# A change to a kernel

A Trainium2 kernel in raw Bass. Each change is traced through the code before it is run; then its result is given, and at the end why.

## The inputs

From the reference program:

~~~python
kernel_name = 'mk_flamingo_gated_d2_seqx_r8_5d1c3a'
~~~

The reference program's inputs, by name, type and shape:

~~~text
x: float32 [64, 64, 256]
ctx_2048: float32 [64, 64, 256]
g_xattn: float32 [2]
g_ffn: float32 [2]
L0_xattn_Wq: float32 [256, 256]
L0_xattn_bq: float32 [256]
L0_xattn_Wk: float32 [256, 256]
L0_xattn_bk: float32 [256]
L0_xattn_Wv: float32 [256, 256]
L0_xattn_bv: float32 [256]
L0_xattn_Wo: float32 [256, 256]
L0_xattn_bo: float32 [256]
L0_ffn_gate_w: float32 [16, 256]
L0_ffn_gate_b: float32 [16]
L0_ffn_w1: float32 [16, 176, 256]
L0_ffn_b1: float32 [16, 176]
L0_ffn_w2: float32 [16, 256, 176]
L0_ffn_b2: float32 [16, 256]
L0_ffn_w3: float32 [16, 176, 256]
L0_ffn_b3: float32 [16, 176]
L0_ffn_ws1: float32 [352, 256]
L0_ffn_bs1: float32 [352]
L0_ffn_ws2: float32 [256, 352]
L0_ffn_bs2: float32 [256]
L0_ffn_ws3: float32 [352, 256]
L0_ffn_bs3: float32 [352]
L1_xattn_w: float32 [256]
L1_xattn_u: float32 [256]
L1_ffn_gate_weight: float32 [64, 256]
L1_ffn_gate_up_weights: float32 [64, 256, 192]
L1_ffn_down_weights: float32 [64, 96, 256]
~~~

## The kernel

This version passes the check below. Parts that the changes do not touch are left out, as marked.

~~~python
from contextlib import ExitStack
import concourse.bass as bass
from concourse import mybir
F32 = mybir.dt.float32
BF16 = mybir.dt.bfloat16
I32 = mybir.dt.int32
U32 = mybir.dt.uint32
ALU = mybir.AluOpType
ACT = mybir.ActivationFunctionType
AX = mybir.AxisListType.X
P = 128
D = 256
KC = D // P
NTOK = 64 * 64
NT = NTOK // P
GT = 4
GS = GT * P
NG = NTOK // GS
HEADS = 16
HD = D // HEADS
# ... lines 21 to 28 left out
HS = 352
HSP = [128, 128, 96]
CHOICES = 8
TD = 16
YB = 8
HB = 4
NB = TD // HB
WB = 8
CH1 = CHOICES + 1
# ... lines 38 to 43 stand in the diff
class Layer:
    def __init__(self, name, experts, top, hidden, chunks, bias):
        self.name, self.E, self.K, self.H, self.NC, self.bias = name, experts, top, hidden, chunks, bias
        self.MH = hidden // chunks
        self.tiles = -(-(NTOK * top // P + experts - 1) // TD) * TD
        self.up0 = 2 * KC * hidden
        self.W = self.up0 + chunks * D
        self.bits = (experts - 1).bit_length()
L0 = Layer("a", 16, 6, 176, 2, True)
L1 = Layer("b", 64, 8, 96, 1, False)
MT = max(L0.tiles, L1.tiles)
def flamingo(nc, x, ctxT, gates, wqkvT, bqkv, woT, bo, gate0T, gate0b, exp0, exp0b, sh1T, sh3T, sh2T, shb, bs2,
# ... lines 56 to 58 left out
    x_d = nc.dram_tensor("x_d", (P, NT * D), F32).ap()
    xs_d = {L.name: nc.dram_tensor(f"xs_{L.name}", (L.tiles * P, RW), F32).ap() for L in (L0, L1)}
    void_d = nc.dram_tensor("void_d", (VE * P, RW), F32).ap()
    y_d = {L.name: nc.dram_tensor(f"y_{L.name}", (NTOK * CHOICES + VE * P, D), F32).ap() for L in (L0, L1)}
    ctx = ExitStack()
    with ctx:
        names = {}
        def sb_in(stack):
            def sb(name, shape, dt=F32):
                names[name] = names.get(name, 0) + 1
                return stack.enter_context(nc.sbuf_tensor(f"{name}_{names[name]}", shape, dt))
            return sb
        def sem(name):
            return ctx.enter_context(nc.semaphore(name))
        sb = sb_in(ctx)
        big = NT * D * 4
        x_res = nc.alloc_sbuf_tensor_at("x_res", [P, NT, D], F32, offset=nc.sbuf_top - big)
        ident = sb("ident", [P, P])
        ones = sb("ones", [P, P])
        ones_h = sb("ones_h", [P, P], BF16)
        before = sb("before", [P, P], BF16)
        tgate = sb("tgate", [P, 4])
        stats = sb("stats", [P, NT, 6])
        mean = sb("mean", [P, NT])
        rstd = sb("rstd", [P, NT])
        mean_v = sb("mean_v", [P, NT])
        tmp_t = sb("tmp_t", [P, NT])
        slot_of = sb("slot_of", [P, NT, CHOICES], I32)
# ... lines 87 to 89 left out
        tail = sb("tail", [P, NT, CH1 + 1])
# ... lines 91 to 93 left out
        h_y = sb("h_y", [P, YB, D])
        e_xT = h_y[:].rearrange("p (s c a) d -> p s c (a d)", s=2, c=KC)
        ps = ctx.enter_context(nc.psum_tensor("ps", [P, 8, 512], F32))
# ... lines 97 to 119 left out
        def routing(s_, E):
            r = dict(
                p=s_("r_p", [P, GT, E]), by=s_("r_by", [P, GT, E]), hot=s_("r_hot", [P, GT, E]),
                ge=s_("r_ge", [P, GT, E]), s=s_("r_s", [P, GT, E]), m=s_("r_m", [P, GT, E], BF16),
                t1=s_("r_t1", [P, GT]), t2=s_("r_t2", [P, GT]), val=s_("r_val", [P, GT, CHOICES]),
                idx=s_("r_idx", [P, GT, CHOICES], U32), sl=s_("r_sl", [P, GT, CHOICES]), ie=s_("r_ie", [P, E]),
                cnt=[s_(f"r_cnt{i}", [P, E]) for i in range(2)], K=[s_(f"r_K{i}", [P, E]) for i in range(2)],
# ... lines 127 to 129 left out
                acc=s_("r_acc", [P, MT]), acc_h=s_("r_acc_h", [P, MT], BF16), fl=s_("r_fl", [P, MT]),
                word=s_("r_word", [1, MT // 4]))
            return r
        with ExitStack() as st:
            s_ = sb_in(st)
            s_("h_x", [P, NB, HB, RW])
            r_l = {"a": routing(s_, L0.E)}
            hot4 = s_("hot4", [P, GT, L0.K, L0.E])
            hot4p = s_("hot4p", [P, GT, L0.K, L0.E])
# ... lines 139 to 154 left out
            v_rows = s_("v_rows", [P, VE, RW])
            g0_end = nc.sbuf_base
        with ExitStack() as st:
            s_ = sb_in(st)
            s_("h_x", [P, NB, HB, RW])
# ... lines 160 to 162 left out
        with ExitStack() as st:
            s_ = sb_in(st)
            h_x = s_("h_x", [P, NB, HB, RW])
            h_ix = s_("h_ix", [P, NB * HB], I32)
            h_oh = s_("h_oh", [P, HB, CH1])
            h_mw = s_("h_mw", [P, HB, 2, CH1])
            h_sum = s_("h_sum", [P, NB, HB, 2])
            h_xT = s_("h_xT", [P, 2, KC, P])
            h_sg = s_("h_sg", [P, 2, L0.H])
            h_h = s_("h_h", [P, 2, L0.H])
# ... lines 173 to 178 stand in the diff
                w_all1 = s1("w_all1", [P, L1.E * L1.W])
                in_front = (nc.sbuf_top - big - w1_base) // (L1.W * 4)
            h_gu = s_("h_gu", [P, 2, 2 * L0.H])
            w_bias = s_("w_bias", [P, L0.E * 2 * L0.H])
            if nc.sbuf_base < g0_end:
                s_("gap", [P, (g0_end - nc.sbuf_base) // 4])
            w_all0 = s_("w_all0", [P, L0.E * L0.W])
            assert nc.sbuf_base <= nc.sbuf_top - big, (nc.sbuf_base, nc.sbuf_top - big)
        with ExitStack() as st:
            s_ = sb_in(st)
            s_("h_x", [P, NB, HB, RW])
# ... lines 190 to 201 left out
            w_max = s_("w_max", [P, GB, SEQ])
            w_p = s_("w_p", [P, KC, GB, SEQ + 1])
            w_q = s_("w_q", [P, KC, GB, SEQ + 1])
            w_n = s_("w_n", [P, KC, GB, SEQ])
            w_d = s_("w_d", [P, KC, GB, SEQ])
            w_m = s_("w_m", [P, GB, SEQ])
            w_y = s_("w_y", [P, KC, GB, SEQ])
            w_end = nc.sbuf_base
            k_a = s_("k_a", [P, 2, GT // 2, L0.K * D])
# ... lines 211 to 217 stand in the diff
        stage_done = sem("stage_done")
        spacer = sem("spacer")
        in_sem = sem("in_sem")
        in_count = [0]
        x_in = [sem(f"x_in{q}") for q in range(4)]
        const_ready = sem("const_ready")
        tanh_done = sem("tanh_done")
        var_ready = sem("var_ready")
        std_ready = sem("std_ready")
# ... lines 227 to 274 left out
        lay = {}
        for L in (L0, L1):
            n = L.name
            lay[n] = dict(
                row_st=[sem(f"row_st{n}{s}") for s in range(RS)],
                x_in=[sem(f"x_in{n}{s}") for s in range(NB)],
                ix_ready=sem(f"ix_ready{n}"),
                t_done=sem(f"t_done{n}"),
                t_ready=sem(f"t_ready{n}"),
                u_done=sem(f"u_done{n}"),
                b_done=sem(f"b_done{n}"),
                s_done=sem(f"s_done{n}"),
                h_done=sem(f"h_done{n}"),
                ht_done=sem(f"ht_done{n}"),
                ht_ready=sem(f"ht_ready{n}"),
# ... lines 290 to 298 stand in the diff
        wk_yt = sem("wk_yt")
        wk_yu = sem("wk_yu")
        wk_v = [sem(f"wk_v{s}") for s in range(2)]
        wk_vu = sem("wk_vu")
        wk_pad = sem("wk_pad")
        wk_in = sem("wk_in")
        wk_var = sem("wk_var")
        wk_std = sem("wk_std")
        wk_xn = sem("wk_xn")
# ... lines 308 to 312 left out
        w_in = sem("w_in")
        x_st = sem("x_st")
        out_st = sem("out_st")
        void_in = sem("void_in")
        void_st = sem("void_st")
        void1_st = sem("void1_st")
        block = ctx.enter_context(nc.Block())
        stages = ["A", "B", "G0", "H0", "M", "H1", "I1"]
        turn_bank = {"a": 2, "b": 4}
# ... lines 322 to 327 stand in the diff
        def end_stage(eng, name):
            n = stages.index(name) + 1
            eng.drain().then_inc(stage_done, 1)
            eng.wait_ge(stage_done, 5 * n)
        @block.sync
        def _(sp):
            def load(dst, src):
                sp.dma_start(dst, src).then_inc(in_sem, 16)
                in_count[0] += 1
# ... lines 337 to 339 left out
            for q in range(4):
                part = slice(q * NT // 4, (q + 1) * NT // 4)
                sp.dma_start(x_res[:, part, :], x_v[:, part, :]).then_inc(x_in[q], 16)
            load(a_w[:], wqkvT.rearrange("(a p) n -> p a n", p=P))
            load(a_b[:], bqkv)
            load(tgate[:], gates.partition_broadcast(P))
            ctx_v = ctxT.rearrange("(c p) (g n) -> g p c n", p=P, n=GS)
            def a_group(b, s):
                sp.wait_ge(proj_done, 12 * b + 6 * s + 6)
                sp.dma_start(a_ctx[:, s], ctx_v[bass.ds(2 * b + s, 1)].rearrange("a p c n -> (a p) c n"))\
                  .then_inc(ctx_in[s], 16)
            with sp.Fori(0, NG // 2) as b:
                for s in range(2):
                    a_group(b, s)
            end_stage(sp, "A")
            qk_v = qkv_d.rearrange("u j (h d) (t n) -> u j t d h n", h=HEADS, t=TB)
            v_v = qkv_d.rearrange("u j (g d) (t n) -> u j t g d n", g=HEADS, t=TB)
            def kq_load(g, s):
                for t in range(TB):
                    rows = slice(HD * t, HD * t + HD)
                    sp.dma_start(k_diag[s][rows, t], qk_v[bass.ds(g, 1), 0, t].rearrange("a d h n -> (a d) h n"))\
                      .then_inc(kq_in[s], 16)
                    sp.dma_start(q_pad[rows, s, HEADS:2 * HEADS],
                                 qk_v[bass.ds(g, 1), 2, t].rearrange("a d h n -> (a d) h n")).then_inc(kq_in[s], 16)
            def v_load(g):
                for t in range(TB):
                    sp.dma_start(v_diag[HEADS * t:HEADS * t + HEADS, t],
                                 v_v[bass.ds(g, 1), 1, t].rearrange("a g d n -> (a g) d n")).then_inc(v_in, 16)
# ... lines 368 to 376 left out
            with sp.Fori(1, NG // 2 - 1) as b:
# ... lines 378 to 385 left out
            end_stage(sp, "B")
# ... lines 387 to 405 left out
                    sp.dma_start(w_all0[:, e * L0.W:(e + 4) * L0.W].rearrange("p (e n) -> p e n", e=4),
                                 exp0[e:e + 4].rearrange("e p n -> p e n")).then_inc(w_in, 16)
            sp.wait_ge(front_free, 1)
            load(w_bias[:], exp0b.partition_broadcast(P))
            end_stage(sp, "G0")
            def weights1(part):
                e0, end = part
                while e0 < end:
                    e1 = min(e0 + WB, end)
# ... lines 415 to 454 stand in the diff
                    if g:
                        sp.wait_ge(k_done, 2 * g - 1 + h)
                    sp.dma_start(k_a[:, h], y_of[g, :, 2 * h:2 * h + 2, 0:L0.K * D]).then_inc(k_in[h], 16)
            def context_in(g):
                if g >= 2:
                    sp.wait_ge(wk_vu, g - 1)
                sp.dma_start(w_v[:, g % 2], ctx_v[g]).then_inc(wk_v[g % 2], 16)
            def residual_out(g):
                sp.wait_ge(wk_yu, g + 1)
                cols = slice(g * GT * D, (g + 1) * GT * D)
                sp.dma_start(x_d[:, cols], x_res[:].rearrange("p t d -> p (t d)")[:, cols]).then_inc(x_st, 16)
# ... lines 466 to 478 left out
                    context_in(g + 2)
            sp.wait_ge(k_done, 2 * NG)
            weights1(weight_parts[0])
            residual_out(NG - 1)
            weights1(weight_parts[1])
            sp.wait_ge(x_st, 16 * NG)
            sp.wait_ge(g_norm, 2 * NG)
            weights1(weight_parts[2])
# ... lines 487 to 499 stand in the diff
        @block.gpsimd
        def _(pool):
            pool.memset(ones[:], 1.0)
            pool.memset(ones_h[:], 1.0)
            voids = k_diag[0][:].rearrange("p t h n -> p (t h n)")[:, 0:VE * RW].rearrange("p (n c) -> p n c", c=RW)
            pool.memset(voids, 0.0)
            pool.memset(tail[:], 0.0)
            pool.drain()
            pool.affine_select(out=ident[:], in_=ones[:], pattern=[[-1, P]], compare_op=ALU.is_equal, fill=0.0,
# ... lines 509 to 511 left out
            def count(ap, pattern, base=0, step=0):
                pool.iota(ap, pattern=pattern, base=base, channel_multiplier=step,
                          allow_small_or_imprecise_dtypes=True)
            count(tile_no[:], [[1, MT]])
            count(lane[:], [[0, 1]], step=1)
            pool.memset(voids[:, :, D:D + CHOICES], -1.0)
            count(voids[:, :, RW - 1], [[P, VE]], base=NTOK * CHOICES, step=1)
# ... lines 519 to 521 left out
            count(tail[:, :, 1:CH1], [[P * CHOICES, NT], [1, CHOICES]], step=CHOICES)
# ... lines 523 to 528 left out
            end_stage(pool, "A")
            pool.wait_ge(tanh_done, 1)
            pool.wait_ge(bo_in, 16)
            pool.tensor_tensor(bo_row[:], bo_row[:], tgate[:, 0:1].to_broadcast([P, D]), ALU.mult)
            pool.drain()
            for t in range(0, NT, GT):
                pool.tensor_tensor(x_res[:, t:t + GT, :], x_res[:, t:t + GT, :],
                                   bo_row[:].unsqueeze(1).to_broadcast([P, GT, D]), ALU.add)
            end_stage(pool, "B")
# ... lines 538 to 540 left out
            def dispatch(L):
                q = lay[L.name]
                for g in range(NG):
                    pool.wait_ge(g_slot, done[L.name] + g + 1)
                    for j in range(GT):
                        for k in range(L.K):
                            pool.indirect_dma_start(
                                xs_d[L.name], bass.IndirectOffsetOnAxis(ap=slot_of[:, g * GT + j, k:k + 1], axis=0),
                                h_x[:, g % NB, j, :], None).then_inc(q["row_st"][g % NB], 16)
            def dispatched(L):
                for s in range(NB):
                    pool.wait_ge(lay[L.name]["row_st"][s], 16 * GT * L.K * (NG // NB))
            def experts(L):
                q = lay[L.name]
                def body(b):
                    for s in range(TD):
                        i = TD * b + s
                        pool.wait_ge(q["y_done"], i + YB + 1)
                        pool.sem_inc(spacer, 1)
                        pool.indirect_dma_start(
                            y_d[L.name], bass.IndirectOffsetOnAxis(ap=h_ix[:, s:s + 1], axis=0),
                            h_y[:, s % YB, :], None).then_inc(q["y_st"][s % YB], 16)
                for b in range(0, L.tiles // TD):
                    body(b)
                for s in range(YB):
                    pool.wait_ge(q["y_st"][s], 16 * (L.tiles // YB))
# ... lines 567 to 570 left out
            for e in range(L0.E):
                pool.indirect_dma_start(xs_d["a"], bass.IndirectOffsetOnAxis(ap=void_ix[:, e:e + 1], axis=0),
# ... lines 573 to 575 left out
            end_stage(pool, "G0")
            experts(L0)
            end_stage(pool, "H0")
# ... lines 579 to 588 left out
            end_stage(pool, "M")
            experts(L1)
            end_stage(pool, "H1")
            end_stage(pool, "I1")
        @block.tensor
        def _(pe):
            pe.sem_inc(tr_done, 2)
            pe.sem_inc(proj_done, 12)
            for L in (L0, L1):
                for name in ("t_done", "u_done", "ht_done", "d_done"):
                    pe.sem_inc(lay[L.name][name], 2)
            def transposes(n, s):
                pe.wait_ge(xn_ready, n + 1)
                pe.wait_ge(xT_ready, n + 1)
                for j in range(GT):
                    for c in range(KC):
                        m = pe.transpose(ps[:, c, j * P:(j + 1) * P], n_x[:, s, j, c * P:(c + 1) * P], ident[:])
# ... lines 606 to 608 left out
            with pe.Fori(0, NG // 2) as b:
                for s in range(2):
# ... lines 611 to 613 left out
                    for j in range(3 * KC):
# ... lines 615 to 617 left out
                        src = a_ctx if j < 2 * KC else a_xT
                        for c in range(KC):
                            m = pe.matmul(ps[:, 2 + j, :],
                                          a_w[:, (j // KC) * KC + c, (j % KC) * P:(j % KC) * P + P],
                                          src[:, s, c, :], start=(c == 0), stop=(c == KC - 1))
                        m.then_inc(proj_done, 1)
            end_stage(pe, "A")
# ... lines 625 to 638 left out
            def results_back(g):
                pe.wait_ge(o_done, g + 1)
                pe.wait_ge(ot_ready, g + 1)
                for c in range(BC):
                    m = pe.transpose(ps[:, 6 + c // 4, (c % 4) * P:(c % 4 + 1) * P],
                                     o_nm[:, c * P:(c + 1) * P], ident[:])
# ... lines 645 to 653 left out
            def exponentials_back(g, s):
                pe.wait_ge(exp_done, g + 1)
                for c in range(BC):
                    m = pe.transpose(ps[:, 2 + c // 4, (c % 4) * P:(c % 4 + 1) * P],
                                     probs[:, s, c * P:(c + 1) * P], ident[:])
# ... lines 659 to 665 left out
            with pe.Fori(1, NG // 2) as b:
# ... lines 667 to 675 left out
            end_stage(pe, "B")
# ... lines 677 to 686 left out
            def turned(L, g):
                pe.wait_ge(g_norm, done[L.name] + g + 1)
                for j in range(GT):
                    for c in range(KC):
                        m = pe.transpose(ps[:, turn_bank[L.name] + c, j * P:(j + 1) * P], h_x[:, g % NB, j, c * P:(c + 1) * P],
                                         ident[:])
# ... lines 693 to 700 left out
            def ranks(L, g):
                r_m = r_l[L.name]["m"]
                pe.wait_ge(g_hot, done[L.name] + g + 1)
                for j in range(GT):
                    part = ps[:, rank_bank[L.name], j * L.E:(j + 1) * L.E]
                    pe.matmul(part, before[:], r_m[:, j, :], start=True, stop=(j == 0))
                    for i in range(j):
                        pe.matmul(part, ones_h[:], r_m[:, i, :], start=False, stop=(i == j - 1))
# ... lines 709 to 753 left out
                    projected(g + 3)
                if g + 2 < NG:
                    logits(L0, g + 2, e_g0)
                if g + 1 < NG:
                    ranks(L0, g + 1)
                shared_down(g)
            experts_of_tiles(L0, 1)
            end_stage(pe, "G0")
            def experts(L, w_all):
# ... lines 763 to 773 stand in the diff
                    for c in range(KC):
                        m = pe.matmul(ps[:, 2 + s % 2, 0:2 * L.H], h_xT[:, s % 2, c, :],
                                      w_all[:, bass.ds(e * L.W + c * 2 * L.H, 2 * L.H)],
                                      start=(c == 0), stop=(c == KC - 1))
                    m.then_inc(q["u_done"], 1)
                def turn(i, s):
                    pe.wait_ge(q["h_done"], i + 3)
                    for j in range(L.NC):
                        m = pe.transpose(ps[0:h1, 4 + s % 2, j * P:(j + 1) * P],
                                         h_h[:, s % 2, j * h1:(j + 1) * h1], ident[:])
                    m.then_inc(q["ht_done"], 1)
                def down(i, s, e):
                    pe.wait_ge(q["ht_ready"], i + 3)
                    pe.wait_ge(q["y_done"], i + YB - 1)
                    for j in range(L.NC):
                        w = h1 + (1 if L.bias and j == 0 else 0)
                        m = pe.matmul(ps[:, 6 + s % 2, 0:D], h_hT[0:w, s % 2, j, :],
                                      w_all[0:w, bass.ds(e * L.W + L.up0 + j * D, D)],
# ... lines 792 to 819 left out
            end_stage(pe, "H0")
            def choices_summed(g):
                for h in range(2):
# ... lines 823 to 825 left out
                    for k in range(L0.K):
                        m = pe.matmul(ps[:, 2 + h, :], ident[:], k_a[:, h, :, k * D:(k + 1) * D],
                                      start=(k == 0), stop=(k == L0.K - 1))
                    m.then_inc(k_done, 1)
            def keys_turned(g):
                pe.wait_ge(wk_xn, g + 1)
                for j in range(GT):
                    for c in range(KC):
                        m = pe.transpose(ps[:, 4 + c, j * P:(j + 1) * P], w_n1[:, j, c * P:(c + 1) * P], ident[:])
                m.then_inc(wk_tr, 1)
            def states_back(g):
# ... lines 837 to 839 left out
                for j in range(GT):
                    for c in range(KC):
                        m = pe.transpose(ps[:, j // 2, (j % 2) * D + c * P:(j % 2) * D + c * P + P],
                                         w_y[:, c].rearrange("p b t -> p (b t)")[:, j * P:(j + 1) * P], ident[:])
# ... lines 844 to 859 left out
            end_stage(pe, "M")
            experts(L1, w_all1)
            end_stage(pe, "H1")
            end_stage(pe, "I1")
        @block.scalar
        def _(act):
            act.sem_inc(xT_ready, 1)
            act.sem_inc(proj_out, 6)
            act.sem_inc(ot_ready, 1)
            for s in range(2):
                act.sem_inc(qkv_st[s], 16)
                act.sem_inc(o_st[s], 16)
            for L in (L0, L1):
                act.sem_inc(lay[L.name]["t_ready"], 2)
                act.sem_inc(lay[L.name]["ht_ready"], 2)
# ... lines 875 to 878 left out
            act.activation(tgate[:], tgate[:], ACT.Tanh).then_inc(tanh_done, 1)
            std(1)
            qkv_v = qkv_d.rearrange("u j (c p) n -> u p (j c) n", p=P)
            with act.Fori(0, NG // 2) as b:
                for s in range(2):
# ... lines 884 to 894 left out
                    act.dma_start(qkv_v[bass.ds(g, 1)].rearrange("a p j n -> (a p) j n"), a_out[:, s])\
# ... lines 896 to 898 left out
            end_stage(act, "A")
# ... lines 900 to 907 left out
            def results_out(g, s, b):
# ... lines 909 to 913 left out
                act.dma_start(ost_v[bass.ds(g, 1)].rearrange("a p h n -> (a p) h n"), oT[:, s])\
# ... lines 915 to 918 left out
            with act.Fori(1, NG // 2) as b:
# ... lines 920 to 927 left out
            end_stage(act, "B")
            def deviations(L, g):
                act.wait_ge(g_var, done[L.name] + g + 1)
                part = slice(g * GT, g * GT + GT)
                act.activation(rstd[:, part], mean_v[:, part], ACT.Sqrt).then_inc(g_std, 1)
# ... lines 933 to 962 left out
            end_stage(act, "G0")
            def experts(L):
                q = lay[L.name]
                h1 = L.H // L.NC
                def tr(i, s):
                    act.wait_ge(q["t_done"], i + 3)
# ... lines 969 to 971 left out
                def gate(i, s):
# ... lines 973 to 977 left out
                    src = h_gu[:, s % 2, 0:L.H] if L.bias else ps[:, 2 + s % 2, 0:L.H]
                    act.activation(h_sg[:, s % 2, 0:L.H], src, ACT.Silu).then_inc(q["s_done"], 1)
# ... lines 980 to 986 left out
                def void_slots(i):
                    act.dma_start(voids[bass.ds(i, 1)].rearrange("o p c -> (o p) c"),
                                  void_d[0:VT * P].rearrange("(p r) c -> p (r c)", p=P)).then_inc(void1_st, 16)
                EACH = 4
                def body(b, first, voids_too):
# ... lines 992 to 994 left out
                    for s in range(TD):
                        j = TD * b + s
                        tr(j, s)
                        if not (first and s < 1):
                            gate(j - 1, (s - 1) % TD)
# ... lines 1000 to 1003 left out
                split = n_void // EACH + 1 if L is L0 else 1
# ... lines 1005 to 1010 left out
                gate(n - 1, (n - 1) % TD)
# ... lines 1012 to 1015 left out
            end_stage(act, "H0")
            def key_deviations(g):
                act.wait_ge(wk_var, g + 1)
                part = slice(g * GT, g * GT + GT)
                act.activation(rstd[:, part], mean_v[:, part], ACT.Sqrt).then_inc(wk_std, 1)
# ... lines 1021 to 1046 left out
                    key_deviations(g + 1)
                    keys_turned(g + 1)
            end_stage(act, "M")
            experts(L1)
            end_stage(act, "H1")
            end_stage(act, "I1")
        @block.vector
        def _(dve):
            dve.sem_inc(sh_h, 2)
# ... lines 1056 to 1062 stand in the diff
                    dve.bn_stats(stats[:, bass.ds(t, 1), :].rearrange("p a k -> p (a k)"),
                                 x_res[:, bass.ds(t, 1), :].rearrange("p a d -> p (a d)"))
            def moments(nth, have_stats=False):
                if not have_stats:
                    with dve.Fori(0, NG) as g:
                        group_stats(g)
                    dve.drain()
                dve.tensor_tensor(mean[:], stats[:, :, 1], stats[:, :, 4], ALU.add)
                dve.tensor_tensor(tmp_t[:], stats[:, :, 1], stats[:, :, 4], ALU.subtract)
# ... lines 1072 to 1082 left out
            def normed(dst, t):
                return dve.tensor_scalar(dst, x_res[:, bass.ds(t, 1), :].rearrange("p a d -> p (a d)"),
                                         mean[:, bass.ds(t, 1)], rstd[:, bass.ds(t, 1)],
                                         ALU.subtract, ALU.mult)
            def norm_group(n, g, s):
                dve.wait_ge(tr_done, n + 1)
                dve.sem_inc(spacer, 1)
# ... lines 1090 to 1092 left out
            for q in range(4):
                dve.wait_ge(x_in[q], 16)
                for g in range(q * NG // 4, (q + 1) * NG // 4):
                    group_stats(g)
            dve.drain()
            moments(1, have_stats=True)
            with dve.Fori(0, NG // 2) as b:
                for s in range(2):
                    norm_group(2 * b + s, 2 * b + s, s)
            end_stage(dve, "A")
# ... lines 1103 to 1136 left out
            with dve.Fori(1, NG // 2) as b:
# ... lines 1138 to 1142 left out
            end_stage(dve, "B")
            def tiles_of(g, ap):
                return ap[:, bass.ds(g * GT, GT), :]
            def group_of(g, ap):
                return tiles_of(g, ap).rearrange("p t d -> p (t d)")
            def moments_of(g, ready=None):
                part = slice(g * GT, g * GT + GT)
                for t in range(g * GT, g * GT + GT):
                    dve.bn_stats(stats[:, t, :], x_res[:, t, :])
                dve.drain()
                dve.tensor_tensor(tmp_t[:, part], stats[:, part, 1], stats[:, part, 4], ALU.subtract)
                dve.tensor_tensor(mean_v[:, part], stats[:, part, 2], stats[:, part, 5], ALU.add)
                dve.tensor_tensor(mean[:, part], stats[:, part, 1], stats[:, part, 4], ALU.add)
                dve.drain()
                dve.tensor_tensor(tmp_t[:, part], tmp_t[:, part], tmp_t[:, part], ALU.mult)
                dve.tensor_scalar(mean_v[:, part], mean_v[:, part], 1.0 / D, EPS, ALU.mult, ALU.add)
                dve.tensor_scalar(mean[:, part], mean[:, part], 0.5, None, ALU.mult)
                dve.drain()
                dve.scalar_tensor_tensor(mean_v[:, part], tmp_t[:, part], 0.25, mean_v[:, part], ALU.mult, ALU.add)\
                   .then_inc(ready or g_var, 1)
            def normalised_rows(L, g):
                q = lay[L.name]
                part = slice(g * GT, g * GT + GT)
                if g >= NB:
                    dve.wait_ge(q["row_st"][g % NB], 16 * GT * L.K * (g // NB))
                dve.tensor_copy(h_x[:, g % NB, :, RW - CH1 - 1:RW], tail[:, part, :])
                dve.wait_ge(g_std, done[L.name] + g + 1)
                dve.reciprocal(rstd[:, part], rstd[:, part])
                dve.drain()
                for j in range(GT):
                    t = g * GT + j
                    m = dve.tensor_scalar(h_x[:, g % NB, j, 0:D], x_res[:, t, :], mean[:, t:t + 1], rstd[:, t:t + 1],
# ... lines 1175 to 1184 left out
            def chosen_experts(L, g):
                r, shape, K = r_l[L.name], [P, GT, L.E], L.K
                ids = h_x[:, g % NB, :, D:D + CHOICES]
                weights = h_x[:, g % NB, :, D + CHOICES:D + CHOICES + K]
# ... lines 1189 to 1196 left out
                if L is L0:
# ... lines 1198 to 1205 left out
                if L is L0:
# ... lines 1207 to 1209 left out
                    four = [P, GT, K, L.E]
                    dve.tensor_tensor(hot4[:], r["ie"][:].unsqueeze(1).unsqueeze(1).to_broadcast(four),
                                      h_x[:, g % NB, :, D:D + K].unsqueeze(3).to_broadcast(four), ALU.is_equal)
# ... lines 1213 to 1218 left out
                else:
# ... lines 1220 to 1232 left out
                    dve.tensor_tensor(weights, r["val"][:], r["t1"][:].unsqueeze(2).to_broadcast([P, GT, CHOICES]),
                                      ALU.mult)
            def slots_of(L, g):
# ... lines 1236 to 1240 left out
                K0, K = r["K"][g % 2], r["K"][1 - g % 2]
# ... lines 1242 to 1251 left out
                dve.tensor_scalar(K[:], r["up"][:], -ROUND, None, ALU.add)
                dve.drain()
                dve.tensor_tensor(r["new"][:], K[:], K0[:], ALU.subtract)
# ... lines 1255 to 1260 left out
                dve.tensor_tensor(r["d"][:], end[:], K[:], ALU.subtract)
                dve.tensor_tensor(r["dg"][:], end[:], ident[:, 0:E], ALU.mult)
# ... lines 1263 to 1277 left out
                dve.scalar_tensor_tensor(r["lim"][:], K[:], float(P), cnt[:], ALU.mult, ALU.subtract)
# ... lines 1279 to 1281 left out
            def tiles_of_experts(L, nth):
                r, E, n = r_l[L.name], L.E, L.tiles
                acc = r["acc"][:, 0:n]
                dve.tensor_scalar(acc, tile_no[:, 0:n], r["endc"][:, 0:1], None, ALU.is_ge)
                dve.drain()
                for g in range(1, NG):
                    dve.scalar_tensor_tensor(acc, tile_no[:, 0:n], r["endc"][:, g:g + 1], acc, ALU.is_ge, ALU.add)
                    dve.drain()
                dve.tensor_copy(r["acc_h"][:, 0:n], acc).then_inc(tiles_done, 1)
# ... lines 1291 to 1325 left out
            def no_rows_yet(L):
                r = r_l[L.name]
                for ap in (r["cnt"][0], r["K"][0], r["end"][0], r["off"], r["lim"]):
                    dve.memset(ap[:], 0.0)
                dve.memset(r["base"][:], 1.0)
                if L.K < CHOICES:
                    dve.memset(h_x[:, :, :, D + CHOICES + L.K:D + 2 * CHOICES], 0.0)
            def attended(g):
                dve.wait_ge(op_done, g + 1)
                dve.scalar_tensor_tensor(group_of(g, x_res), ps[:, 0:2, :].rearrange("p a n -> p (a n)"),
                                         tgate[:, 0:1], group_of(g, x_res), ALU.mult, ALU.add)
# ... lines 1337 to 1344 left out
            def shared_added(g):
# ... lines 1346 to 1352 left out
                x_now = group_of(g, x_res)
                dve.scalar_tensor_tensor(x_now, e_z[:].rearrange("p h d -> p (h d)"), tgate[:, 2:3], x_now,
# ... lines 1355 to 1380 left out
                if g + 2 == NG:
                    empty_slots()
                shared_added(g)
                if g + 2 < NG:
                    chosen_experts(L0, g + 2)
                if g + 3 < NG:
                    normalised_rows(L0, g + 3)
            tiles_of_experts(L0, 1)
            dve.drain().then_inc(front_free, 1)
# ... lines 1390 to 1403 stand in the diff
                    dve.reduce_sum(h_sum[:, m].rearrange("p j v -> p (j v)"),
                                   h_mw[:].rearrange("p j v k -> p (j v) k"), AX)
                    dve.drain()
                    dve.tensor_copy(h_ix[:, HB * m:HB * m + HB], h_sum[:, m, :, 1]).then_inc(q["ix_ready"], 1)
                    dve.drain()
                def hidden(i, s, e):
                    if L.bias:
                        dve.wait_ge(q["u_done"], i + 3)
                        dve.tensor_tensor(h_gu[:, s % 2, :], ps[:, 2 + s % 2, 0:2 * L.H],
                                          w_bias[:, bass.ds(e * 2 * L.H, 2 * L.H)], ALU.add).then_inc(q["b_done"], 1)
                        dve.drain()
                    src = h_gu[:, s % 2, L.H:2 * L.H] if L.bias else ps[:, 2 + s % 2, L.H:2 * L.H]
                    dve.wait_ge(q["ht_done"], i + 1)
                    dve.wait_ge(q["s_done"], i + 1)
                    dve.tensor_tensor(h_h[:, s % 2, 0:L.H], src, h_sg[:, s % 2, 0:L.H], ALU.mult)\
                       .then_inc(q["h_done"], 1)
                def result(i, s, used):
                    if used is not None:
                        dve.wait_ge(q["y_st"][s % YB], 16 * used)
                        dve.sem_inc(spacer, 1)
                    dve.wait_ge(q["d_done"], i + 3)
# ... lines 1425 to 1430 stand in the diff
                        known[0:4] = four_experts(dve, L, TD // 4 * b - 1)
                    for s in range(TD):
                        j = TD * b + s
                        if not (first and s < 1):
                            hidden(j - 1, (s - 1) % TD, known[s + 3])
                        if L.bias and s % 4 == 0:
                            known[s + 4:s + 8] = four_experts(dve, L, TD // 4 * b + s // 4)
                        if not (first and s < 3):
# ... lines 1439 to 1449 stand in the diff
                for b in range(1, L.tiles // TD):
                    body(b, False)
                n = L.tiles
                used = n // YB - 1
                result(n - 3, (n - 3) % TD, used)
# ... lines 1455 to 1488 stand in the diff
            experts(L0)
            end_stage(dve, "H0")
            def choices_added(g):
                dve.wait_ge(k_done, 2 * g + 2)
                dve.scalar_tensor_tensor(group_of(g, x_res), ps[:, 2:4, :].rearrange("p a n -> p (a n)"),
                                         tgate[:, 2:3], group_of(g, x_res), ALU.mult, ALU.add).then_inc(k_used, 1)
                dve.drain()
                moments_of(g, wk_var)
            def keys(g):
                part = slice(g * GT, g * GT + GT)
                dve.wait_ge(wk_std, g + 1)
                dve.reciprocal(rstd[:, part], rstd[:, part])
                dve.drain()
                for j in range(GT):
                    t = g * GT + j
                    m = dve.tensor_scalar(w_n1[:, j, :], x_res[:, t, :], mean[:, t:t + 1], rstd[:, t:t + 1],
# ... lines 1505 to 1552 left out
            def residual(g):
                dve.wait_ge(wk_yt, g + 1)
                dve.scalar_tensor_tensor(group_of(g, x_res), ps[:, 0:2, :].rearrange("p a n -> p (a n)"),
                                         tgate[:, 1:2], group_of(g, x_res), ALU.mult, ALU.add).then_inc(wk_yu, 1)
# ... lines 1557 to 1586 left out
                if g < NG:
                    over_time(g, 1)
                if g:
                    slots_of(L1, g - 1)
                if g + 1 < NG:
                    keys(g + 1)
                if g < NG:
                    divided(g)
            tiles_of_experts(L1, 2)
# ... lines 1596 to 1602 stand in the diff
    import concourse.bacc as bacc
    from concourse.bass_utils import run_bass_kernel_spmd
    a = {k: np.asarray(v) for k, v in inputs.items()}
    def cols(v, n=1):
        v = np.pad(v, (0, -len(v) % P))
        return np.ascontiguousarray(v.reshape(-1, P).T)
    f = np.float32
    wqkvT = np.concatenate([a["L0_xattn_W" + n].T for n in "kvq"])
    bqkv = np.concatenate([cols(a["L0_xattn_b" + n]) for n in "kvq"], axis=1)
# ... lines 1612 to 1624 left out
    feeds = dict(
        x=a["x"].reshape(NTOK, D),
        ctxT=np.ascontiguousarray(a["ctx_2048"].reshape(NTOK, D).T),
# ... lines 1628 to 1638 left out
    for name, v in feeds.items():
        v = np.ascontiguousarray(v)
        arrays[f"in_{name}"] = v
        args.append(nc.dram_tensor(f"in_{name}", v.shape, mybir.dt.from_np(v.dtype), kind="ExternalInput").ap())
    args.append(nc.dram_tensor("out_x", (NTOK, D), F32, kind="ExternalOutput").ap())
# ... lines 1644 to 1646 left out
~~~

## The check

Each version is built for the chip and then run in the instruction-level simulator with its race detector on. The run must end, and the outputs must be finite and agree with the reference within bounds. A version can fail by a data race, a semaphore race, a deadlock, NaN or inf, wrong values, a read of memory that it has not written, or a refusal by the build. The simulator fills memory that was never written with NaN and refuses most reads of bytes that still belong to an earlier tile. The race detector takes semaphore waits and drains, with what follows from them, as order. Queue order serves between TensorE's matmuls and transposes, except in the row-tile case below; on another engine it does not order a compute instruction's write after an earlier compute instruction's read, whatever the distance. It also counts as data races, when nothing orders them, two engines on one PSUM bank and 32-partition quadrant, reads included; two matmuls from different row tiles of one tiling mode into one bank and quadrant; and two Pool instructions in which different Q7 cores both read or both write the same 16 partitions, the cores being counted from each operand's start partition. A wait on an engine's compute instruction covers its earlier compute instructions. Most reads of SBUF or PSUM bytes last written under another tensor's name are refused, padding included.

## Change 1, to the kernel above

~~~diff
--- before.py
+++ after.py
@@ -38,6 +38,8 @@
 META = CHOICES + 2 * CH1
 RW = D + META
 RS = NB
+SUM_ROOM = 8
+NB_OF = {"a": NB, "b": NB - 1}
 ROUND = 12582912.0
 VT = YB
 VE = 16
@@ -173,6 +175,8 @@
             h_hT = s_("h_hT", [P, 2, L0.NC, P])
             with ExitStack() as st1:
                 s1 = sb_in(st1)
+                s_b = s1("s_b", [P, CHOICES // 2 * D])
+                s_x = s1("s_x", [P, 2, D])
                 if nc.sbuf_base < g1_end:
                     s1("gap1", [P, (g1_end - nc.sbuf_base) // 4])
                 w1_base = nc.sbuf_base
@@ -211,7 +215,9 @@
             assert nc.sbuf_base <= nc.sbuf_top - big, (nc.sbuf_base, nc.sbuf_top - big)
         with ExitStack() as st:
             s_ = sb_in(st)
-            c_a = s_("c_a", [P, 2, GT, CHOICES * D])
+            s_("h_x", [P, NB, HB, RW])
+            c_a = s_("c_a", [P, GT, CHOICES * D])
+            c_x = s_("c_x", [P, GT, D])
             assert nc.sbuf_base <= nc.sbuf_top - big
         free_first = -(-(w_end - w1_base) // (L1.W * 4))
         weight_parts = [(free_first, in_front), (0, free_first), (in_front, L1.E)]
@@ -290,9 +296,12 @@
                 d_done=sem(f"d_done{n}"),
                 y_done=sem(f"y_done{n}"),
                 y_st=[sem(f"y_st{n}{s}") for s in range(YB)],
-                a_in=[sem(f"a_in{n}{s}") for s in range(2)],
-                a_used=sem(f"a_used{n}"),
             )
+        s_in = [sem(f"s_in{h}") for h in range(2)]
+        sx_in = sem("sx_in")
+        s_done = sem("s_done")
+        c_in = [sem(f"c_in{j}") for j in range(GT)]
+        c_done = sem("c_done")
         wk_y = sem("wk_y")
         wk_t = sem("wk_t")
         wk_e = sem("wk_e")
@@ -322,6 +331,13 @@
         logit_bank = {"a": 2, "b": 6}
         rank_bank = {"a": 3, "b": 7}
         done = {"a": 0, "b": NG}
+        def tiles_of_groups(n):
+            return NTOK // NG * L1.K // P * n + L1.E - 1
+        sum_at = {}
+        for t in range(NT - GT):
+            ready = tiles_of_groups(t // GT + 1) + SUM_ROOM
+            sum_at[t] = ready + (8 if t // GT < NG - 2 else 6) * (t % GT)
+        halves = [h_x[:, NB - 1].rearrange("p j c -> p (j c)")[:, 0:CHOICES // 2 * D], s_b[:]]
         def four_experts(eng, L, q):
             word = eng.value_load(tile_w[0:1, bass.ds(q, 1)], min_val=0, max_val=(1 << 4 * L.bits) - 1)
             return [(word >> L.bits * k) & (L.E - 1) for k in range(4)]
@@ -415,40 +431,43 @@
                     sp.dma_start(w_all1[:, e0 * L1.W:e1 * L1.W].rearrange("p (e n) -> p e n", e=e1 - e0),
                                  exp1[e0:e1].rearrange("e p n -> p e n")).then_inc(w_in, 16)
                     e0 = e1
+            def of_tokens(L):
+                return y_d[L.name][0:NTOK * CHOICES, :].rearrange("(g t p k) d -> g p t (k d)", g=NG, p=P, k=CHOICES)
+            out_v = out.rearrange("(t p) d -> t p d", p=P)
+            def token_in(t):
+                if t % GT == 0:
+                    n = tiles_of_groups(t // GT + 1)
+                    for s in range(YB):
+                        sp.wait_ge(lay["b"]["y_st"][s], 16 * ((n - s + YB - 1) // YB))
+                if t:
+                    sp.wait_ge(s_done, t)
+                of = of_tokens(L1)[t // GT, :, t % GT, :]
+                for h in range(2):
+                    sp.dma_start(halves[h], of[:, h * CHOICES // 2 * D:(h + 1) * CHOICES // 2 * D]).then_inc(s_in[h], 16)
+                if t >= 2:
+                    sp.wait_ge(out_st, 16 * (t - 1))
+                sp.dma_start(s_x[:, t % 2], x_d[:, t * D:(t + 1) * D]).then_inc(sx_in, 16)
+                if t:
+                    token_out(t - 1)
+            def token_out(t):
+                sp.dma_start(out_v[t], s_x[:, t % 2]).then_inc(out_st, 16)
             def slots(L):
                 q = lay[L.name]
+                nb = NB_OF[L.name]
                 rows = xs_d[L.name].rearrange("(n p) c -> p n c", p=P)
-                def batch(m, s):
-                    sp.dma_start(h_x[:, s], rows[:, bass.ds(m * HB, HB), :]).then_inc(q["x_in"][s], 16)
-                for s in range(NB):
-                    batch(s, s)
+                load_at = {}
+                if L is L1:
+                    for t, step in sum_at.items():
+                        load_at.setdefault((step - SUM_ROOM + 3) // HB + nb - 1, []).append(t)
                 n = L.tiles // HB
-                def next_batch(m, s):
-                    sp.wait_ge(q["t_done"], HB * (m - NB + 1) + 2)
-                    sp.wait_ge(q["ix_ready"], m - NB + 1)
-                    batch(m, s)
-                for b in range(1, n // NB):
-                    for s in range(NB):
-                        next_batch(NB * b + s, s)
-                for m in range(n // NB * NB, n):
-                    next_batch(m, m % NB)
-            def of_tokens(L):
-                return y_d[L.name][0:NTOK * CHOICES, :].rearrange("(g t p k) d -> g p t (k d)", g=NG, p=P, k=CHOICES)
-            def sums(L):
-                q = lay[L.name]
-                src = of_tokens(L)
-                with sp.Fori(0, NG // 2) as b:
-                    for s in range(2):
-                        g = 2 * b + s
-                        sp.wait_ge(q["a_used"], g + 1)
-                        if L is L1:
-                            sp.dma_start(x_res[:, bass.ds(g * GT, GT), :].rearrange("p t d -> p (t d)"),
-                                         x_d[:, bass.ds(g * GT * D, GT * D)]).then_inc(q["a_in"][s], 16)
-                        sp.dma_start(c_a[:, s, :, 0:L.K * D],
-                                     src[bass.ds(g, 1), :, :, 0:L.K * D].rearrange("o p t d -> (o p) t d"))\
-                          .then_inc(q["a_in"][s], 16)
-            slots(L0)
-            end_stage(sp, "H0")
+                for m in range(max(n, max(load_at, default=0) + 1)):
+                    if m < n:
+                        if m >= nb:
+                            sp.wait_ge(q["t_done"], HB * (m - nb + 1) + 2)
+                            sp.wait_ge(q["ix_ready"], m - nb + 1)
+                        sp.dma_start(h_x[:, m % nb], rows[:, m * HB:(m + 1) * HB, :]).then_inc(q["x_in"][m % nb], 16)
+                    for t in load_at.get(m, []):
+                        token_in(t)
             y_of = of_tokens(L0)
             def choices_in(g):
                 for h in range(2):
@@ -487,13 +506,16 @@
             end_stage(sp, "M")
             slots(L1)
             end_stage(sp, "H1")
-            sums(L1)
-            o_v = out.rearrange("(g t p) d -> g p t d", g=NG, p=P)
-            with sp.Fori(0, NG) as g:
-                sp.wait_ge(lay["b"]["a_used"], g + 3)
-                sp.dma_start(o_v[bass.ds(g, 1)].rearrange("a p t d -> (a p) t d"),
-                             x_res[:, bass.ds(g * GT, GT), :]).then_inc(out_st, 16)
-            sp.wait_ge(out_st, 16 * NG)
+            sp.wait_ge(s_done, NT - GT)
+            token_out(NT - GT - 1)
+            for j in range(GT):
+                t = NT - GT + j
+                sp.dma_start(c_x[:, j], x_d[:, t * D:(t + 1) * D]).then_inc(c_in[j], 16)
+                sp.dma_start(c_a[:, j], of_tokens(L1)[NG - 1, :, j, :]).then_inc(c_in[j], 16)
+            for j in range(GT):
+                sp.wait_ge(c_done, j + 1)
+                sp.dma_start(out_v[NT - GT + j], c_x[:, j]).then_inc(out_st, 16)
+            sp.wait_ge(out_st, 16 * NT)
             end_stage(sp, "I1")
         n_load = {"A": 3, "H0": 4}
         w_count = {"a": L0.E // 4, "b": L0.E // 4 + sum(-(-(e1 - e0) // WB) for e0, e1 in weight_parts)}
@@ -763,11 +785,12 @@
                 q = lay[L.name]
                 h1 = L.H // L.NC
                 def tr(i, s, b):
+                    nb = NB_OF[L.name]
                     if s % HB == 0:
-                        pe.wait_ge(q["x_in"][s // HB], 16 * b + 16)
+                        pe.wait_ge(q["x_in"][i // HB % nb], 16 * (i // HB // nb) + 16)
                     for c in range(KC):
-                        m = pe.transpose(ps[:, s % 2, c * P:(c + 1) * P], h_x[:, s // HB, s % HB, c * P:(c + 1) * P],
-                                         ident[:])
+                        m = pe.transpose(ps[:, s % 2, c * P:(c + 1) * P],
+                                         h_x[:, i // HB % nb, s % HB, c * P:(c + 1) * P], ident[:])
                     m.then_inc(q["t_done"], 1)
                 def up(i, s, e):
                     pe.wait_ge(q["t_ready"], i + 3)
@@ -1056,7 +1079,6 @@
             for L in (L0, L1):
                 dve.sem_inc(lay[L.name]["h_done"], 2)
                 dve.sem_inc(lay[L.name]["y_done"], YB)
-                dve.sem_inc(lay[L.name]["a_used"], 2)
             def group_stats(g):
                 for j in range(GT):
                     t = g * GT + j
@@ -1390,14 +1412,16 @@
             end_stage(dve, "G0")
             def experts(L):
                 q = lay[L.name]
-                def compare(i, m, b):
-                    dve.wait_ge(q["x_in"][m], 16 * b + 16)
-                    dve.tensor_tensor(h_oh[:, :, 0:CHOICES], h_x[:, m, :, D:D + CHOICES],
+                nb = NB_OF[L.name]
+                def compare(i):
+                    slot = i // HB % nb
+                    dve.wait_ge(q["x_in"][slot], 16 * (i // HB // nb) + 16)
+                    dve.tensor_tensor(h_oh[:, :, 0:CHOICES], h_x[:, slot, :, D:D + CHOICES],
                                       tile_ef[:, bass.ds(i, HB)].unsqueeze(2).to_broadcast([P, HB, CHOICES]),
                                       ALU.is_equal)
-                def pick(m):
+                def pick(i):
                     dve.drain()
-                    dve.tensor_tensor(h_mw[:], h_x[:, m, :, D + CHOICES:RW].rearrange("p j (v k) -> p j v k", v=2),
+                    dve.tensor_tensor(h_mw[:], h_x[:, i // HB % nb, :, D + CHOICES:RW].rearrange("p j (v k) -> p j v k", v=2),
                                       h_oh[:].unsqueeze(2).to_broadcast([P, HB, 2, CH1]), ALU.mult)
                 def place_of(m):
                     dve.drain()
@@ -1425,6 +1449,27 @@
                     dve.tensor_scalar(h_y[:, s % YB, :], ps[:, 6 + s % 2, 0:D],
                                       h_sum[:, s // HB, s % HB, 0:1], None, ALU.mult)\
                        .then_inc(q["y_done"], 1)
+                adds_at = {}
+                for t, step in sum_at.items():
+                    for part in range(4):
+                        adds_at.setdefault(step + part, []).append((t, part))
+                def add_token(t, part):
+                    gate = tgate[:, 3:4]
+                    x_t = s_x[:, t % 2, :]
+                    if part < 2:
+                        a = halves[part]
+                        dve.wait_ge(s_in[part], 16 * t + 16)
+                        dve.tensor_tensor(a[:, 0:2 * D], a[:, 0:2 * D], a[:, 2 * D:4 * D], ALU.add)
+                    elif part == 2:
+                        dve.drain()
+                        dve.tensor_tensor(halves[0][:, 0:2 * D], halves[0][:, 0:2 * D], halves[1][:, 0:2 * D], ALU.add)
+                        dve.drain()
+                        dve.tensor_tensor(halves[0][:, 0:D], halves[0][:, 0:D], halves[0][:, D:2 * D], ALU.add)
+                    else:
+                        dve.wait_ge(sx_in, 16 * t + 16)
+                        dve.drain()
+                        dve.scalar_tensor_tensor(x_t, halves[0][:, 0:D], gate, x_t, ALU.mult, ALU.add)\
+                           .then_inc(s_done, 1)
                 def body(b, first):
                     known = [None] * (4 + TD)
                     if L.bias and not first:
@@ -1439,11 +1484,14 @@
                             used = TD // YB * b + (s - 3) // YB
                             result(j - 3, (s - 3) % TD, None if first and s < 3 + YB else used)
                         if s % HB == 0:
-                            compare(j, s // HB, b)
+                            compare(j)
                         elif s % HB == 1:
-                            pick(s // HB)
+                            pick(j)
                         elif s % HB == 2:
                             place_of(s // HB)
+                        if L is L1:
+                            for t, part in adds_at.get(j, []):
+                                add_token(t, part)
                 dve.memset(h_oh[:], 1.0)
                 dve.drain()
                 body(0, True)
@@ -1455,34 +1503,6 @@
                 hidden(n - 1, (n - 1) % TD, four_experts(dve, L, n // 4 - 1)[3] if L.bias else None)
                 result(n - 2, (n - 2) % TD, used)
                 result(n - 1, (n - 1) % TD, used)
-            def sums(L, gate):
-                q = lay[L.name]
-                with dve.Fori(0, NG // 2) as b:
-                    for s in range(2):
-                        g = 2 * b + s
-                        n = 16 * (2 if L is L1 else 1)
-                        dve.wait_ge(q["a_in"][s], n * b + n)
-                        dve.sem_inc(spacer, 1)
-                        def part(k, n):
-                            return c_a[:, s, :, k * D:(k + n) * D]
-                        half = L.K // 2
-                        dve.tensor_tensor(part(0, half), part(0, half), part(half, half), ALU.add)
-                        dve.drain()
-                        if L is L0:
-                            acc = part(1, 1)
-                            dve.tensor_tensor(part(0, 1), part(0, 1), part(2, 1), ALU.add)
-                            dve.drain()
-                        else:
-                            acc = part(1, 1)
-                            dve.tensor_tensor(part(0, 2), part(0, 2), part(2, 2), ALU.add)
-                            dve.drain()
-                        dve.tensor_tensor(acc, acc, part(0, 1), ALU.add)
-                        dve.drain()
-                        dve.scalar_tensor_tensor(tiles_of(g, x_res), acc, gate, tiles_of(g, x_res),
-                                                 ALU.mult, ALU.add).then_inc(q["a_used"], 1)
-                        if L is L0:
-                            dve.drain()
-                            group_stats(g)
             dve.memset(h_hT[:], 1.0)
             dve.wait_ge(in_sem, 16 * n_load["H0"])
             dve.drain()
@@ -1596,7 +1616,16 @@
             end_stage(dve, "M")
             experts(L1)
             end_stage(dve, "H1")
-            sums(L1, tgate[:, 3:4])
+            for j in range(GT):
+                dve.wait_ge(c_in[j], 32)
+                dve.tensor_tensor(c_a[:, j, 0:4 * D], c_a[:, j, 0:4 * D], c_a[:, j, 4 * D:8 * D], ALU.add)
+                dve.drain()
+                dve.tensor_tensor(c_a[:, j, 0:2 * D], c_a[:, j, 0:2 * D], c_a[:, j, 2 * D:4 * D], ALU.add)
+                dve.drain()
+                dve.tensor_tensor(c_a[:, j, 0:D], c_a[:, j, 0:D], c_a[:, j, D:2 * D], ALU.add)
+                dve.drain()
+                dve.scalar_tensor_tensor(c_x[:, j], c_a[:, j, 0:D], tgate[:, 3:4], c_x[:, j], ALU.mult, ALU.add)\
+                   .then_inc(c_done, 1)
             end_stage(dve, "I1")
 def kernel(**inputs):
     import numpy as np
~~~

### Trace

1. Hunks in order.
 - Constants: `SUM_ROOM = 8`, `NB_OF` (a: 4, b: 3).
 - SBUF: `s_b` (4096 B) and `s_x` (2048 B) after `h_hT`, in `st1`.
 - Last stack: placeholder `h_x`, `c_a` [P,4,2048], `c_x` [P,4,256].
 - Semaphores: `a_in`, `a_used` go; `s_in[2]`, `sx_in`, `s_done`, `c_in[4]`, `c_done` come.
 - Schedule: `tiles_of_groups`, `sum_at`, `halves` (ring slot 3 of `h_x`, and `s_b`).
 - SP: `token_in`, `token_out`, a rewritten `slots`, a new I1 tail.
 - PE: `tr` indexes the ring by `nb`.
 - DVE: `a_used` seed removed, `compare`/`pick` by `nb`, `add_token` added, `sums` removed, new I1 tail.

2. Schedule. RW = 256 + 26 = 282. L1 has 256 + 63 = 319, rounded to 320 tiles, 80 batches. `tiles_of_groups(n)` = 32n + 63. `sum_at[0]` = 95 + 8 = 103, then 111, 119, 127; the group of t=24 has 287 + 8 = 295, 301, 307, 313. The last part runs at 316, inside 0..319. The bound itself: n groups give 4096n rows over 64 experts, and rounding up adds at most 63 tiles. The numbering of tiles by group is in partly left-out lines and is not judged.

3. Do the `token_in` waits cover tiles 0..94 for group 0? `(n - s + YB - 1) // YB` with n=95: s=0 gives 12 (tiles 0..88), s=7 gives 11 (7..87). These are the exact counts. `result` waits for `y_st` before its slot is rewritten, so each semaphore has one scatter in flight and a multiple of 16 means landed data.

4. Can SP and DVE block each other? `load_at` for t=0: (103 - 5)//4 + 2 = 26. Batch 26 waits `t_done` 98, then `token_in(0)` waits for tile 94, whose result DVE issues at step 97. Batches to 26 feed steps to 107, so step 97 is reachable. t=1 sits after batch 28 and waits `s_done` 1, given at step 106, fed by batch 26. Middle, t=12: step 231 - 5 = 226, batch 58, covering steps to 235, and the previous `s_done` came at step 226 or earlier. End, t=27: batch 79 and `s_done` 27 at step 310, fed by batch 77. t=26: batch 77, `s_done` 26 at step 304, fed by batch 76. Each wait is met by work already supplied.

5. Ring of three. x_in for batch m: slot m%3, value 16*(m//3)+16, in both PE and DVE. Batch 3 waits `t_done` 4*1+2 = 6 (seed 2, tiles 0..3) and `ix_ready` 1, so slot 0 has been read by both. L0 keeps nb=4 and the old values. The PE caller lines are left out. Slot 3 is free in L1, and 1024 of its 1128 floats are used, under the name `h_x`.

6. `add_token`: parts 0 and 1 wait `s_in[part]` at 16t+16; part 2 drains before and between its additions; part 3 waits `sx_in` and drains. The next halves are loaded after `s_done` t. So neither a read of stale halves nor an overwrite during the sum remains. All operands are fp32 SBUF on partitions 0..127, legal for VectorE.

7. `s_x` inside H1: `token_in(t)` waits `out_st` 16*(t-1) before reloading slot t%2. At that point outs 0..t-2 have been issued, t-1 of them, so slot t%2 has been stored completely. At t=27 the wait is 416 = 16*26, covering tokens 0..25; token 26 is then stored with no wait of its own.

8. SP tail after H1: `sp.wait_ge(s_done, NT - GT)`, `token_out(NT - GT - 1)`, which is token 27 from `s_x[:, 1]`, and then immediately the `c_x[:, j]` and `c_a[:, j]` loads. Do those destinations share bytes with `s_x`? Both stacks start at the same base with an `h_x` of 18048 B. From its end, the experts stack holds `h_ix` 64, `h_oh` 144, `h_mw` 288, `h_sum` 128, `h_xT` 2048, `h_sg` 1408, `h_h` 1408, `h_hT` 2048: 7536 B in total. Then `s_b` takes 7536..11632 and `s_x` takes 11632..13680, with slot 1 at 12656..13680.

9. In the last stack `c_a` begins at the end of `h_x` and takes 32768 B: `c_a[:, 0]` is 0..8192 and `c_a[:, 1]` is 8192..16384. The latter contains all of `s_x`. Small alignment padding cannot move `s_x` out of an 8 KiB range with thousands of bytes on each side.

10. Does anything order the store's read of `s_x[:, 1]` before the load's write of `c_a[:, 1]`? Between them SP has only DMA issues. The sole later wait on this store is `sp.wait_ge(out_st, 16 * NT)`, after every load. `s_done` orders DVE before the store, not the store before the load. The stage barrier of H1 comes before `token_out(27)`, so it cannot cover it. Both DMAs go through SP's queue, but the Trainium skill's page "DMA: Bandwidth & Descriptors" says that two DMAs through one queue are not ordered and only the completion semaphore orders them. The write is therefore unordered against the read on every schedule. Token 26's store from `s_x[:, 0]` is exposed too: no `out_st` wait follows it before the loads, and the stage barrier drains engines without waiting on that semaphore.

11. Remaining places. `c_in[j]` gets two DMAs and is waited at 32, the full sum. `c_done` guards each final store. Additions on `c_a` have drains between them; the last multiply-add follows a drain. `c_x` lies at 32768..36864, past `s_x`. `c_a[:, 0]` touches only H1 scratch that compute engines read before the barrier. `s_b` and `s_x` precede `w1_base`, so early weight loads stay clear; whether `gap1` absorbs them depends on `g1_end`, in left-out lines. `h_gu` shares bytes with `s_b`, and `w_bias` with both, but only L0, with bias, uses them, in H0.

12. Weighing: the expert loop's waits and ring arithmetic hold, and no deadlock was found. The SP tail reuses `s_x`'s bytes for `c_a[:, 1]` while the store of token 27 may still read them, with no wait between. That is a write-after-read race between two DMAs, independent of timing. The forecast is that the race detector reports it.

Verdict before the run: it fails with a data race (chance of passing: 6 in 100).

### Result

The version produced NaN or inf.

~~~text
NonfiniteError: y_a has 393216 nan elements, 100%
~~~

## Why change 1 failed

Another version passed the same check. Against the failing version:

~~~diff
--- before.py
+++ after.py
@@ -468,6 +468,8 @@
                         sp.dma_start(h_x[:, m % nb], rows[:, m * HB:(m + 1) * HB, :]).then_inc(q["x_in"][m % nb], 16)
                     for t in load_at.get(m, []):
                         token_in(t)
+            slots(L0)
+            end_stage(sp, "H0")
             y_of = of_tokens(L0)
             def choices_in(g):
                 for h in range(2):
~~~

The hunk that rewrites `slots` also deletes the calls `slots(L0)` and `end_stage(sp, "H0")` on SP. After `end_stage(sp, "G0")` SP therefore goes straight to stage M work. `choices_in(0)` has no wait of its own, because `if g:` is false, and it loads `y_of[g, :, 2 * h:2 * h + 2, 0:L0.K * D]`. That slice holds 128 * 2 * 6 * 256 = 393216 elements, the count in the message.

`y_d["a"]` is filled only by the scatters of `experts(L0)` in H0. Those need batches of `xs_d["a"]`, which no instruction now loads, so the slice is all unwritten memory, 100% NaN. The rule is the check's own: the simulator fills memory that was never written with NaN. The count fits one half, and h = 0 is issued first.

The repair restores both lines. The loads feed H0, and `eng.wait_ge(stage_done, 5 * n)` holds SP until every engine has finished it, after `experts` on Pool has waited for all `y_st`. That is a cure.

A chip would be harmed as well: SP would read stale DRAM, and PE and DVE would wait for ever on L0's `x_in`, which nothing increments. The code settles that; it was not run.

The trace in hindsight. Step 1 listed "a rewritten `slots`" and missed the removed lines `slots(L0)` and `end_stage(sp, "H0")`. Step 5 then said "L0 keeps nb=4 and the old values", assuming a call for L0 that no longer exists. Step 12 said that the expert loop's waits hold and that no deadlock was found, on the same assumption; step 4 had examined only L1. Step 4 also mislabels its middle case: `sum_at[12]` is 191 + 8 = 199, with its load after batch 50, while step 231, batch 58 and the previous `s_done` at step 226 belong to t=16. Its conclusion for L1's schedule is not changed by that. The only remaining call is `slots(L1)`, and SP's stages run G0, M, while the others still end H0.

Step 10 claimed a certain race between `token_out(27)` and the load of `c_a[:, 1]`. The passing version has the same tail and passes, so the checker does not object. The overlap in steps 8 and 9 adds up from the printed shapes, but the hazard is write-after-read. The Trainium skill's DMA page says that within one queue of one SDMA engine a later descriptor's completion implies that the earlier one finished reading, and that nothing orders DMAs across the 16 engines. The step used its read-after-write warning without that distinction. Chip safety there stays unclear.

To carry over. When a diff rewrites a helper that several stages call, list every removed call as well as every removed definition, and check that each engine still runs every stage and that something still increments each semaphore the other engines wait on.
